# A change to a kernel

A Trainium2 kernel in raw Bass. Each change is traced through the code before it is run; then its result is given, and at the end why.

## The inputs

The reference program's inputs, by name, type and shape:

~~~text
x: float32 [8, 512, 256]
ctx_1024: float32 [8, 512, 256]
L0_attn_Wq: float32 [256, 256]
L0_attn_bq: float32 [256]
L0_attn_Wk: float32 [256, 256]
L0_attn_bk: float32 [256]
L0_attn_Wv: float32 [256, 256]
L0_attn_bv: float32 [256]
L0_attn_Wp: float32 [256, 256]
L0_attn_bp: float32 [256]
L0_xattn_W_Q: float32 [16, 256, 64]
L0_xattn_W_K: float32 [16, 256, 64]
L0_xattn_W_V: float32 [16, 256, 64]
L0_xattn_W_O: float32 [16, 64, 256]
L0_xattn_b_Q: float32 [16, 64]
L0_xattn_b_K: float32 [16, 64]
L0_xattn_b_V: float32 [16, 64]
L0_xattn_b_O: float32 [256]
L0_ffn_Wg: float32 [8, 256]
L0_ffn_W1: float32 [8, 512, 256]
L0_ffn_b1: float32 [8, 512]
L0_ffn_W2: float32 [8, 512, 256]
L0_ffn_b2: float32 [8, 512]
L0_ffn_W3: float32 [8, 256, 512]
L0_ffn_b3: float32 [8, 256]
~~~

## The kernel

This version passes the check below. Parts that the changes do not touch are left out, as marked.

~~~python
from contextlib import ExitStack
import numpy as np
import concourse.bass as bass
from concourse import mybir
F32 = mybir.dt.float32
F32R = mybir.dt.float32r
BF16 = mybir.dt.bfloat16
FP8 = mybir.dt.float8e4
U32 = mybir.dt.uint32
I32 = mybir.dt.int32
ALU = mybir.AluOpType
ACT = mybir.ActivationFunctionType
AX_X = mybir.AxisListType.X
P = 128
NB, SEQ, DIM = 8, 512, 256
TOK = NB * SEQ
TT = SEQ // P
DC = DIM // P
LIN_D = 16
HEADS, HD = 16, 64
PAIRS = HEADS // 2
INNER = HEADS * HD
UNITS = HEADS * TT
ORDER = (3, 0, 2, 1)
NE, FF, TOPK = 8, 512, 2
# ... lines 26 to 33 stand in the diff
DEPTH = 4
LOOK = 6
BUFS = 8
EPS = 1e-5
# ... lines 38 to 44 stand in the diff
    t = np.zeros((P, C_COLS), np.float32)
    t[:, C_IDENT:C_IDENT + P] = r == c
    t[:, C_TRI:C_TRI + P] = r < c
# ... lines 48 to 57 stand in the diff
    t[:, C_LANE + 6] = -0.5
    t[:, C_LANE + 7] = -0.5
    return t
def unit(u):
    return u // (2 * TT), ORDER[u // 2 % TT], u % 2
def at(i, per, k):
# ... lines 64 to 70 stand in the diff
class Round:
    def __init__(self, i, base, norms, own=True, tail=True, ahead=True):
        self.i, self.base = i, base
        self.own, self.tail, self.ahead = own, tail, ahead
        self.tail_norm, self.ahead_norm = norms, norms + (1 if tail else 0)
        self.table = sorted(TABLE_OWN * own + TABLE_TAIL * tail + TABLE_NEXT * ahead)
    def number(self, job, k=0):
        return self.base + [(j, n) for _, j, n in self.table if j not in "KQ"].index((job, k))
    def slot(self, u):
        return [(job, k) for s, job, k in self.table if s == u]
def in_bank7(table):
    return sum(job not in "KQ" for _, job, _ in table)
PER_ROUND = in_bank7(TABLE_OWN + TABLE_TAIL + TABLE_NEXT)
# ... lines 84 to 89 left out
    return Round(0, in_bank7(TABLE_NEXT), 1, tail=False)
# ... lines 91 to 94 left out
def epilogue():
    return Round(NB, NB * PER_ROUND - in_bank7(TABLE_TAIL), 2 * NB - 1, own=False, ahead=False)
PRODUCTS = NB * PER_ROUND
# ... lines 98 to 103 stand in the diff
            return ctx.enter_context(nc.sbuf_tensor(name, shape, dt))
        def sem(name):
            return ctx.enter_context(nc.semaphore(name))
        PS = ctx.enter_context(nc.psum_tensor("PS", [P, 8, 512], F32))
        cst = sb("cst", [P, C_COLS])
        ident = cst[:, C_IDENT:C_IDENT + P]
# ... lines 110 to 117 stand in the diff
        wOH, wOL = (w3L[:, 8 * SEQ + n * PAIRS * DIM:8 * SEQ + (n + 1) * PAIRS * DIM].rearrange("p (a b) -> p a b", b=DIM)
                    for n in range(2))
        hTH, hTL = (sb(name, [P, FF], F32R) for name in ("hTH", "hTL"))
        ARENA = 32 * 1024
        arena = sb("arena", [P, ARENA])
        used = [0, 0]
        def view(stage, *shape, dt=F32):
            n = int(np.prod(shape)) * (4 if dt in (F32, U32, I32) else 2 if dt == BF16 else 1) // 4
            a = used[stage]
            used[stage] += n
            assert used[stage] <= ARENA, used
            v = arena[:, a:a + n]
            if dt != F32:
                v = v.bitcast(dt)
            if len(shape) > 1:
                names = "abc"[:len(shape)]
                v = v.rearrange(f"p ({' '.join(names)}) -> p {' '.join(names)}",
                                **dict(zip(names[1:], shape[1:])))
            return v
# ... lines 137 to 163 left out
        PT = [view(0, TT, SEQ) for _ in range(4)]
        wO_raw = PT[0].rearrange("p a b -> p (a b)").rearrange("p (a b) -> p a b", b=DIM)
        stage_w = [prob[:, n * BUFS // 2:(n + 1) * BUFS // 2].rearrange("p a b -> p (a b)") for n in range(2)]
        w1_sb, w2_sb = view(1, NE * DC * FF), view(1, NE * DC * FF)
        w3_raw = w1_sb
# ... lines 169 to 197 stand in the diff
        xgT = view(1, 2, DIM)
        g_s, v_s = view(1, 2, FF), view(1, 2, FF)
        silu_s, h_s = view(1, 2, FF), view(1, 2, FF)
        yo = view(1, 2, DIM)
        used[1] = 0
# ... lines 203 to 205 left out
        s_const, s_wq, s_wlin, s_wo = sem("const_in"), sem("wq_in"), sem("lin_weights_in"), sem("wo_in")
        s_wraw = [sem(f"raw_weights_in{q}") for q in range(4)]
        s_w3, s_w12 = sem("w3_in"), sem("w12_in")
        s_wOH, s_wOL, r_w3h, r_w3l = sem("wO_rounded"), sem("wO_rest"), sem("w3_rounded"), sem("w3_rest")
        s_cb, s_wexp, s_wmag, s_wadd, s_wcvt = sem("consts_bf16"), sem("w_exponents"), sem("w_magic"), sem("w_added"), sem("w_rounded")
        s_nbQ, s_wscaled = sem("scaled_bQ"), sem("scaled_WQ")
        s_xT, s_xr, s_cT, s_x2out = sem("xT_in"), sem("x_rows_in"), sem("ctx_in"), sem("x2_out")
        p7, x7 = sem("bank7_mm"), sem("bank7_read")
        d_z = sem("Z_rest")
        p_kq, a_h, d_l = sem("KQ_mm"), sem("KQ_rounded"), sem("KQ_rest")
        p_s, p_t, p_z = sem("score_mm"), sem("probT_mm"), sem("z_mm")
        a_k, a_e, a_t = sem("k_exp_relu"), sem("exp_done"), sem("probT0_sb")
        d_kf, d_qf, d_ce, d_cm = sem("k_feat"), sem("q_feat"), sem("ctx_exponents"), sem("ctx_magic")
# ... lines 219 to 227 stand in the diff
        m_xt, m_xs, m_g, m_v, m_ht, m_o = sem("xgT_mm"), sem("xgT_sb"), sem("g_mm"), sem("v_mm"), sem("hT_mm"), sem("o_mm")
        m_hl, m_gb, m_vb, m_si_, m_h, m_hs, m_yo = sem("hT_rest"), sem("g_bias"), sem("v_bias"), sem("silu"), sem("h_sb"), sem("hT_sb"), sem("yo_sb")
        c_mix, c_sum, c_pre, c_st, c_mv, c_ve, c_rs, c_o = sem("mix_half"), sem("mix_plus_x2"), sem("mix_pre"), sem("mix_stats"), sem("mix_mv"), sem("mix_ve"), sem("mix_rstd"), sem("mix_out")
        s_passed = sem("waits_passed")
# ... lines 232 to 240 left out
        ds = bass.ds
# ... lines 242 to 244 left out
        def _(sp):
# ... lines 246 to 267 left out
            sp.dma_start(bQ_c, bQ.rearrange("(c p) -> p c", p=P), allow_slow_non_contiguous=True).then_inc(s_wo, 16)
# ... lines 269 to 274 stand in the diff
            sp.wait_ge(g_cq, 1)
# ... lines 276 to 286 left out
            sp.wait_ge(x7, last_round().number("V", PAIRS - 1) + 1)
# ... lines 288 to 299 left out
            sp.wait_ge(x7, PRODUCTS)
# ... lines 301 to 304 left out
            sp.dma_start(b3_b, b3.partition_broadcast(P)).then_inc(s_w12, 16)
# ... lines 306 to 311 stand in the diff
                a, n, h = i * GT * P, GT * P, i % DEPTH
                sp.dma_start(yy[:, h], y_d[a * TOPK:(a + n) * TOPK, :]
                             .rearrange("(a p j) d -> p a (j d)", p=P, j=TOPK)).then_inc(c_in[h], 16)
# ... lines 315 to 326 left out
        def _(pe):
            mm = nc.tensor.matmul
            B6, B7 = PS[:, 6, :], PS[:, 7, :]
# ... lines 330 to 341 left out
            def vTk(r):
# ... lines 343 to 390 left out
            def x2T(r, k):
                pe.wait_ge(d_x2, at(r.i, TT, 0))
                for t in range(TT):
                    last = nc.tensor.transpose(B7[:, t * P:(t + 1) * P], x1_s[:, t, k * P:(k + 1) * P], ident)
                return last
            def gate(r):
                for t in range(TT):
                    for k in range(DC):
# ... lines 399 to 404 stand in the diff
                    wait_past(pe, d_l, r.i, 2 * PAIRS, kq_events(job, k) - 1)
                    (proj_k if job == "K" else proj_q)(r, k).then_inc(p_kq, 1)
                    return
                if r.tail or r.number(job, k) > 0:
                    pe.wait_ge(x7, r.number(job, k))
                if job == "V":
                    last = proj_v(r, k)
                elif job == "wo":
                    last = out_rows(r, k)
                elif job == "x2T":
# ... lines 415 to 420 stand in the diff
                    last = kv_rows(r, k)
                elif job == "vTk":
                    last = vTk(r)
                elif job == "vTkWp":
# ... lines 425 to 430 left out
            def scores(r, u):
                p, t, _ = unit(u)
# ... lines 433 to 487 left out
            for u in range(0, LOOK, 2):
                scores(prologue(), UNITS + u)
# ... lines 490 to 492 left out
            run(last_round())
# ... lines 494 to 510 stand in the diff
                pe.wait_ge(m_in[h], at(nth, 16, 16))
                for k in range(DC):
                    last = nc.tensor.transpose(PS[:, 0, k * P:(k + 1) * P], xg[:, h, k * P:(k + 1) * P], ident)
# ... lines 514 to 530 left out
            def down(e, s, nth, h, bank_read, value):
                pe.wait_ge(bank_read, value)
                pe.wait_ge(m_hl, at(s, 1, 1))
                wH, wL = (w[:, ds(e * (FC * DIM), FC * DIM)] for w in (w3H, w3L))
                for f in range(FC):
                    for n, (h_part, w_part) in enumerate(((hTH, wH), (hTH, wL), (hTL, wH))):
# ... lines 537 to 543 stand in the diff
            up_g(e, *tile(0, 0))
# ... lines 545 to 547 left out
            with pe.Fori(0, (MOE_TILES - 1) // 2) as u:
# ... lines 549 to 560 left out
        def _(act):
            A = nc.scalar.activation
            B6, B7 = PS[:, 6, :], PS[:, 7, :]
# ... lines 564 to 633 left out
            act.wait_ge(p7, epilogue().number("wo", TT - 1) + 1)
            def round_w3(e):
                part = slice(e * FC * DIM, (e + 1) * FC * DIM)
                A(w3H[:, part], w3_raw[:, part], ACT.Copy).then_inc(r_w3h, 1)
            for e in range(NE // 2):
                round_w3(e)
            for _, job, k in epilogue().table:
                read(epilogue(), job, k)
                if (job, k) == ("x2T", 0):
# ... lines 643 to 656 stand in the diff
            def hidden(s, nth, h):
                act.wait_ge(m_ht, at(s, 1, 1))
                A(hTH[:, :], PS[:, 5, :], ACT.Copy).then_inc(m_hs, 1)
            silu(*tile(0, 0))
            with act.Fori(0, (MOE_TILES - 1) // 2) as u:
# ... lines 662 to 665 left out
            for i in range(GROUPS):
# ... lines 667 to 669 left out
                for t in range(GT):
                    A(zz[:, i % DEPTH, t, :], yy[:, i % DEPTH, t, 0:DIM], ACT.Copy,
                      scale=gates[:, 0, i * GT + t:i * GT + t + 1]).then_inc(c_mix, 1)
        @block.vector
        def _(ve):
            V = nc.vector
            def row_stats(t, pre, st, pre_done, value, done_st):
                ve.wait_ge(pre_done, value)
                V.bn_stats(st[:, t, 0:6], pre[:, t, :]).then_inc(done_st, 1)
            def mean_var(t, st, mvt, done_st, value, done_mv):
                wait_alone(ve, done_st, value)
# ... lines 681 to 687 stand in the diff
                    ve.wait_ge(a_h, at(r.i, 2 * PAIRS, kq_events(job, k)))
                    V.scalar_tensor_tensor(low[:, k % 2, :], B6, bias[:, k:k + 1], high[:, k % 2, :].bitcast(F32),
                                           ALU.add, ALU.subtract).then_inc(d_l, 1)
                    return
                if job == "wo":
# ... lines 693 to 695 left out
                ve.wait_ge(p7, r.number(job, k) + 1)
                if job == "V":
                    V.tensor_tensor(V_s[:, k % 2], B7.rearrange("p (a b) -> p a b", b=P),
                                    bV_b[:, k * P:(k + 1) * P].unsqueeze(1).to_broadcast([P, TT, P]), ALU.add).then_inc(x7, 1)
# ... lines 700 to 707 stand in the diff
                    V.tensor_tensor(bd_s, B7[:, 0:DIM].rearrange("p (a b) -> p a b", b=P),
                                    cst[:, C_BLOCK:C_BLOCK + P].unsqueeze(1).to_broadcast([P, DC, P]), ALU.mult).then_inc(x7, 1)
                else:
                    V.tensor_tensor(xr_s[:, 2 * k:2 * k + 2, :], B7.rearrange("p (a b) -> p a b", b=DIM),
                                    xr_s[:, 2 * k:2 * k + 2, :], ALU.add).then_inc(x7, 1)
            def q_feature(r, m):
                ve.wait_ge(x7, r.number("q", m) + 1)
                V.scalar_tensor_tensor(q_s[:, m, :], q_s[:, m, :], 1.0, rq_s, ALU.min, ALU.add).then_inc(d_qf, 1)
            def k_feature(r, t):
                ve.wait_ge(a_k, at(r.i, TT, TT + t + 1))
                V.scalar_tensor_tensor(kv_s[:, t, 0:DIM], ek_s, 1.0, rk_s, ALU.min, ALU.add).then_inc(d_kf, 1)
# ... lines 719 to 752 left out
            def row_min(r, u):
                n = (unit(u)[1] + 1) * P
                ve.wait_ge(p_s, at(r.i, UNITS, u + 1))
                b = u % BUFS
                wait_past(ve, p_t, r.i, UNITS, u - BUFS + 1)
                V.tensor_tensor_reduce(prob[:, b, 0:n], PS[:, u % 4, 0:n], cst[:, C_MASK + SEQ - n:C_MASK + SEQ], 1.0, 3.0 * FAR,
                                       ALU.add, ALU.min, smin[:, b:b + 1]).then_inc(d_min, 1)
            def row_inv(r, u):
                ve.wait_ge(a_e, at(r.i, UNITS, u + 1))
                V.reciprocal(sinv[:, u % BUFS:u % BUFS + 1], ssum[:, u % BUFS:u % BUFS + 1]).then_inc(d_inv, 1)
# ... lines 763 to 768 stand in the diff
                    if u + LOOK - 2 < UNITS or r.ahead:
                        row_inv(r, u + LOOK - 2)
                    for job, k in r.slot(u - 1):
                        if job not in ("K", "Q"):
# ... lines 773 to 777 left out
                    if e == 1:
                        ve.wait_ge(p_t, at(r.i, UNITS, u + 1))
                        V.tensor_copy(PT[2 * (p % 2) + 1][:, 0:t + 1, t * P:(t + 1) * P],
                                      PS[:, 5, 0:(t + 1) * P].rearrange("p (a b) -> p a b", b=P)).then_inc(d_t, 1)
# ... lines 782 to 792 left out
                    for job, k in r.slot(u - 3):
                        if job == "kv":
                            k_feature(r, k)
                    if r.tail and u == 11:
# ... lines 797 to 802 stand in the diff
                        lin_mean_var(r)
                    if r.ahead and u in (45, 46):
                        x1q_rows(r, u - 45)
                    if u in (22, 23):
# ... lines 807 to 812 stand in the diff
            def round_weights(n):
                _, wt, k, c = raw_w[n]
# ... lines 815 to 817 left out
                V.tensor_scalar(magic[:, m:m + 512].bitcast(U32), raw_bits[:, q:q + 512].bitcast(U32), 0x7F800000, None,
                                ALU.bitwise_and).then_inc(s_wexp, 1)
# ... lines 820 to 823 left out
                V.tensor_tensor(magic[:, m:m + 512], raw_bits[:, q:q + 512], magic[:, m + 512:m + 1024], ALU.add).then_inc(s_wadd, 1)
# ... lines 825 to 831 left out
            for n, (_, job, k) in enumerate(r.table):
# ... lines 833 to 854 left out
                if n + 1 == 2 * N_WRAW // 3:
                    ve.wait_ge(s_wcvt, n + 1)
                    V.tensor_scalar(wQ, wQ, -1.0 / HD ** 0.5, None, ALU.mult).then_inc(s_wscaled, 1)
            for u in range(LOOK):
                row_min(r, UNITS + u)
            for u in range(LOOK - 2):
                row_inv(r, UNITS + u)
            run(first_round())
# ... lines 863 to 880 stand in the diff
                V.tensor_tensor(w3L[:, part], w3_raw[:, part], w3H[:, part].bitcast(F32), ALU.subtract).then_inc(r_w3l, 1)
            r = epilogue()
            z_rest(r, -1)
            for _, job, k in r.table:
                if job == "gate":
# ... lines 886 to 921 stand in the diff
            while d < NE:
                V.tensor_copy(cb[:, 0:d], ca[:, 0:d])
# ... lines 924 to 974 stand in the diff
                ve.wait_ge(m_xt, at(s, 1, 1))
                V.tensor_copy(xgT[:, h, :], PS[:, 0, 0:DIM]).then_inc(m_xs, 1)
            def gate_bias(s, nth, h):
                e = expert_of(s)
                ve.wait_ge(m_g, at(s, 1, 1))
                V.tensor_tensor(g_s[:, h, :], PS[:, 1 + h, :], b1_b[:, ds(e * FF, FF)], ALU.add).then_inc(m_gb, 1)
            def hidden_rest(s, nth, h):
                ve.wait_ge(m_hs, at(s, 1, 1))
                V.tensor_tensor(hTL[:, :], PS[:, 5, :], hTH[:, :].bitcast(F32), ALU.subtract).then_inc(m_hl, 1)
# ... lines 984 to 1038 left out
        def _(po):
            G = nc.gpsimd
# ... lines 1041 to 1061 left out
            def context_subtract(r, n):
                if n == 0:
                    po.wait_ge(g_ca, at(r.i, 1, 2))
                    if r.own:
                        po.wait_ge(p7, r.number("V", PAIRS - 1) + 1)
                signal(G.tensor_tensor(quarter(cq_s, n), quarter(cT_s, n), quarter(qm_s, n), ALU.subtract), n, g_cq)
            def x1_plus_bias(r, n):
                if n == 0:
                    if not r.tail:
                        po.wait_ge(s_wo, 16 * 6)
                    po.wait_ge(d_x1, at(r.i, TT, TT))
                signal(G.tensor_tensor(x1_s[:, n, :], x1_s[:, n, :], bO_b, ALU.add), n, g_res2)
            def lin_rstd(r):
                wait_alone(po, d_mv, at(r.ahead_norm, TT, TT))
                rsqrt(rstd1, mv1, g_ve, at(r.ahead_norm, 1, 1), g_rs)
# ... lines 1077 to 1082 stand in the diff
                    wait_alone(po, d_inv, at(r.i, UNITS, u + 1))
                    b = u % BUFS
                    G.tensor_scalar(prob[:, b, 0:n], prob[:, b, 0:n], sinv[:, b:b + 1], 1.0, ALU.mult, ALU.mult).then_inc(g_n, 1)
                    if r.tail and u == 14:
# ... lines 1087 to 1090 left out
                        x_plus_bias(r, u - 36)
                    if r.ahead and u in range(40, 44):
# ... lines 1093 to 1098 stand in the diff
            for n in range(TT):
                x_plus_bias(prologue(), n)
# ... lines 1101 to 1105 left out
            run(first_round())
            for i in range(1, NB - 1):
# ... lines 1108 to 1122 stand in the diff
                wait_alone(po, m_yo, at(s, 1, 1))
                G.indirect_dma_start(out=y_d, out_offset=bass.IndirectOffsetOnAxis(ap=s_idx[:, h:h + 1], axis=0),
# ... lines 1125 to 1138 stand in the diff
            gather(*tile(0, 1))
            transposed(*tile(0, 0))
            gather(*tile(0, 2))
            for k in (1, 2):
                transposed(*tile(0, k))
                gather(*tile(0, k + 2))
                scatter(*tile(0, k - 1), first=k == 1, second=k == 2)
            with po.Fori(1, (MOE_TILES - 1) // 2) as u:
                for k in (1, 2):
                    transposed(*tile(u, k))
# ... lines 1149 to 1156 stand in the diff
            add_x2(0)
            add_x2(1)
            for i in range(GROUPS):
                if i + 2 < GROUPS:
                    add_x2(i + 2)
                po.wait_ge(c_mv, GT * (i + 1))
# ... lines 1163 to 1165 left out
def kernel(x, ctx_1024, L0_attn_Wq, L0_attn_bq, L0_attn_Wk, L0_attn_bk, L0_attn_Wv, L0_attn_bv, L0_attn_Wp, L0_attn_bp,
# ... lines 1167 to 1172 left out
    def cols(w):
# ... lines 1174 to 1190 left out
~~~

## The check

Each version is built for the chip and then run in the instruction-level simulator with its race detector on. The run must end, and the outputs must be finite and agree with the reference within bounds. A version can fail by a data race, a semaphore race, a deadlock, NaN or inf, wrong values, a read of memory that it has not written, or a refusal by the build. The simulator fills memory that was never written with NaN and refuses most reads of bytes that still belong to an earlier tile.

## Change 1, to the kernel above

~~~diff
--- before.py
+++ after.py
@@ -26,8 +26,11 @@
 FC = FF // P
 ROWTILES = TOK // P
 MOE_TILES = TOK * TOPK // P + NE - 1
-LIST_COLS = MOE_TILES + 2
-HOT = 8
+TILE_COLS = MOE_TILES + 2
+PAGES = TOK // P
+LIST_COLS = NE * PAGES + 1
+LIST_ROW = 512
+LIST_BITS = 9
 DUMP = TOK * TOPK
 GT = 2
 GROUPS = ROWTILES // GT
@@ -38,7 +41,8 @@
 FAR = 1e30
 C_IDENT, C_TRI, C_BLOCK, C_IOTA, C_LANE = 0, P, 2 * P, 3 * P, 4 * P
 C_CODE = C_LANE + 8
-C_MASK = C_CODE + ROWTILES
+C_BASE = C_CODE + ROWTILES * TOPK
+C_MASK = C_BASE + NE
 C_COLS = C_MASK + SEQ
 def constants():
     r, c = np.arange(P)[:, None], np.arange(P)[None, :]
@@ -48,10 +52,10 @@
     t[:, C_BLOCK:C_BLOCK + P] = r // LIN_D == c // LIN_D
     t[:, C_IOTA:C_IOTA + P] = c
     t[:, C_LANE] = np.arange(P)
-    t[:, C_LANE + 1] = DUMP + 1 + np.arange(P)
-    t[:, C_LANE + 2] = 2 * np.arange(P) + 1
-    t[:, C_LANE + 3] = 2 * np.arange(P) + 2
-    t[:, C_CODE:C_CODE + ROWTILES] = np.arange(ROWTILES)
+    t[:, C_LANE + 1] = DUMP + np.arange(P)
+    n = np.arange(ROWTILES * TOPK)[None, :]
+    t[:, C_CODE:C_CODE + ROWTILES * TOPK] = TOPK * (n // (TT * TOPK) * SEQ + n % TT * P + r) + n // TT % TOPK
+    t[:, C_BASE:C_BASE + NE] = np.arange(NE) * TOK
     t[:, C_MASK + SEQ - P:C_MASK + SEQ] = np.where(c > r, FAR, 0.0)
     t[:, C_LANE + 4] = -0.5
     t[:, C_LANE + 5] = -0.5
@@ -64,7 +68,7 @@
     return i * per + k
 TABLE_OWN = ([(2 * TT * p + 1, "V", p + 1) for p in range(PAIRS - 1)]
              + [(2 * TT * p + n, job, p + 2) for p in range(PAIRS - 2) for n, job in ((3, "K"), (6, "Q"))])
-TABLE_TAIL = [(3, "wo", 0), (4, "wo", 1), (6, "wo", 2), (8, "wo", 3), (15, "x2T", 0), (18, "x2T", 1), (21, "gate", 0)]
+TABLE_TAIL = [(3, "wo", 0), (4, "wo", 1), (6, "wo", 2), (8, "wo", 3), (15, "x2T", 0), (18, "x2T", 1), (21, "gate", 0), (34, "pre", 0)]
 TABLE_NEXT = [(12, "kv", 0), (13, "kv", 1), (19, "kv", 2), (20, "kv", 3), (23, "q", 0), (26, "q", 1), (28, "vTk", 0),
               (31, "vTkWp", 0), (38, "y", 0), (39, "y", 1), (51, "x1T", 0), (53, "x1T", 1),
               (52, "K", 0), (54, "Q", 0), (57, "V", 0), (59, "K", 1), (62, "Q", 1)]
@@ -98,6 +102,7 @@
 def decoder_kernel(nc, x, xT, cT, Wq, Wk, Wv, Wp, bq, bk, bv, bp, WQ, WK, WV, WO, bQ, bK, bV, bO,
                    WgT, W1T, b1, W2T, b2, W3T, b3, consts, out):
     x2_d = nc.dram_tensor("x2_rows", (TOK, DIM), F32, kind="Internal").ap()
+    list_d = nc.dram_tensor("slot_lists", (P * LIST_ROW, 1), U32, kind="Internal").ap()
     y_d = nc.dram_tensor("expert_rows", (DUMP + P, DIM), F32, kind="Internal").ap()
     with ExitStack() as ctx:
         def sb(name, shape, dt=F32):
@@ -110,8 +115,16 @@
         ident_b = sb("ident_b", [P, P], BF16)
         tri_b = sb("tri_b", [P, P], BF16)
         ones_b = sb("ones_b", [P, P], BF16)
-        logits = sb("logits", [P, ROWTILES, NE])
-        gates = sb("gates", [P, TOPK, ROWTILES])
+        logits, top, topi = sb("logits", [P, TT, NE]), sb("top", [P, TT, NE]), sb("topi", [P, TT, NE], U32)
+        gap, gates = sb("gap", [P, ROWTILES]), sb("gates", [P, TOPK, ROWTILES])
+        choice, hot = sb("choice", [P, TOPK, TT]), sb("hot", [P, TOPK, TT, NE])
+        both_b, pre = sb("both_b", [P, TT * NE], BF16), sb("pre", [P, 2, TT, NE])
+        running, before = sb("running", [P, TT + 1, NE]), sb("before", [P, TT, NE])
+        place, place_i = sb("place", [P, TOPK * TT]), sb("place_i", [P, TOPK * TT], I32)
+        lane_i, entry = sb("lane_i", [P, TOPK * TT], I32), sb("entry", [P, 2, TOPK * TT], U32)
+        code_u = sb("code_u", [P, ROWTILES * TOPK], U32)
+        lists, gather_l = sb("lists", [P, LIST_COLS], U32), sb("gather_l", [P, LIST_COLS], U32)
+        expert, column = sb("expert", [P, TILE_COLS], I32), sb("column", [P, TILE_COLS], I32)
         w3H, w3L = (sb(name, [P, NE * FC * DIM], F32R) for name in ("w3H", "w3L"))
         ZH, ZL = (w3H[:, n * PAIRS * SEQ:(n + 1) * PAIRS * SEQ].rearrange("p (a b) -> p a b", b=SEQ) for n in range(2))
         QH, QL, KH, KL = (w3L[:, n * 2 * SEQ:(n + 1) * 2 * SEQ].rearrange("p (a b) -> p a b", b=SEQ) for n in range(4))
@@ -169,29 +182,11 @@
         W2_EARLY = (EARLY - NE * DC * FF) // (DC * FF)
         b1_b, b2_b, b3_b = view(1, NE * FF), view(1, NE * FF), view(1, NE * DIM)
         mark = used[1]
-        top = view(1, ROWTILES, NE)
-        topi = view(1, ROWTILES, NE, dt=U32)
-        choice = view(1, TOPK, ROWTILES)
-        lane_hot = view(1, 2, HOT, P, dt=BF16)
-        used[1] -= 2 * HOT * P // 2
-        onehot = view(1, TOPK, ROWTILES * NE)
-        run_a, run_b = view(1, ROWTILES, NE), view(1, ROWTILES, NE)
-        both_b = view(1, ROWTILES * NE, dt=BF16)
-        before = view(1, ROWTILES, NE)
         etiles, etiles_i = view(1, NE), view(1, NE, dt=I32)
-        cum_a, cum_b = view(1, NE), view(1, NE)
-        slot = view(1, TOPK, ROWTILES)
-        slot_i, tile_i, lane_i = (view(1, TOPK * ROWTILES, dt=I32) for _ in range(3))
-        tile_f, lane_f = view(1, TOPK * ROWTILES), view(1, TOPK * ROWTILES)
-        past = view(1, LIST_COLS, NE)
-        used[1] -= LIST_COLS * NE
-        tile_hot, code_hot = view(1, 2, HOT, LIST_COLS), view(1, 2, HOT, 2 * LIST_COLS, dt=BF16)
-        hi_s, code, empty = view(1, LIST_COLS), view(1, LIST_COLS), view(1, LIST_COLS)
-        expert_f = view(1, LIST_COLS)
-        expert = sb("expert", [P, LIST_COLS], I32)
-        gather_l = sb("gather_l", [P, LIST_COLS], U32)
-        scatter_l = sb("scatter_l", [P, LIST_COLS], U32)
-        code_i = view(1, LIST_COLS, dt=I32)
+        cum_a, cum_b, spare = view(1, NE), view(1, NE), view(1, NE)
+        past, skipped = view(1, TILE_COLS, NE), view(1, TILE_COLS, NE)
+        expert_f, column_f = view(1, TILE_COLS), view(1, TILE_COLS)
+        gate_a, gate_b = view(1, ROWTILES), view(1, ROWTILES)
         used[1] = mark
         xg = view(1, 2, DIM)
         g_idx, s_idx = sb("g_idx", [P, 2], U32), sb("s_idx", [P, 2], U32)
@@ -219,9 +214,10 @@
         d_st, d_mv, d_x1, d_xq, d_x2 = sem("ln_stats"), sem("ln_mean_var"), sem("x1_rows"), sem("x1q_rows"), sem("x2_rows_sb")
         d_min, d_inv, d_t, a_z = sem("row_min"), sem("row_inv"), sem("probT1_sb"), sem("Z_rounded")
         g_ca, g_cq, g_res, g_ve, g_rs, g_n, g_res2 = sem("ctx_added"), sem("ctx_rounded"), sem("x_plus_bias"), sem("var_eps"), sem("rstd"), sem("prob_normed"), sem("x1_plus_bias")
-        r_d, r_e, r_pre, r_hot, r_list, r_tab = sem("route_dve"), sem("route_exp"), sem("prefix_mm"), sem("hot_ready"), sem("list_mm"), sem("tables_ready")
-        r_gap = sem("logit_gap")
-        r_lane, r_tile, r_low, r_high = sem("lane_hot"), sem("tile_hot"), sem("code_low"), sem("code_high")
+        r_d, r_e, r_hot, r_tab = sem("route_dve"), sem("route_exp"), sem("hot_ready"), sem("tables_ready")
+        r_gap, r_entry, r_map = sem("logit_gap"), sem("entries_ready"), sem("tile_map_ready")
+        s_empty, s_lists = sem("lists_empty"), sem("lists_in")
+        s_list = [sem(f"entries_out{h}") for h in range(2)]
         m_gi, m_si = sem("gather_idx"), sem("scatter_idx")
         m_in, m_out = [sem(f"tokens_in{h}") for h in range(2)], [sem(f"rows_out{h}") for h in range(2)]
         c_in, s_out = [sem(f"mix_in{h}") for h in range(DEPTH)], [sem(f"out_stored{h}") for h in range(2)]
@@ -269,6 +265,8 @@
             sp.dma_start(bK_c, bK.rearrange("(c p) -> p c", p=P), allow_slow_non_contiguous=True).then_inc(s_wo, 16)
             sp.dma_start(bV_b, bV.partition_broadcast(P)).then_inc(s_wo, 16)
             sp.dma_start(bO_b, bO.partition_broadcast(P)).then_inc(s_wo, 16)
+            sp.wait_ge(r_entry, 1)
+            sp.dma_start(list_d.rearrange("(p c) o -> p (c o)", c=LIST_ROW)[:, 0:LIST_COLS], lists[:, :]).then_inc(s_empty, 16)
             def store_x2(i):
                 sp.wait_ge(d_x2, at(i, TT, TT))
                 sp.dma_start(x2_d[ds(i * SEQ, SEQ), :].rearrange("(a p) d -> p a d", p=P), x1_s).then_inc(s_x2out, 16)
@@ -306,6 +304,9 @@
             for q in range(1, 4):
                 sp.wait_ge(r_w3l, (q + 1) * NE // 4)
                 load_w1(q * NE // 4, (q + 1) * NE // 4)
+            sp.wait_ge(s_list[0], 16 * ROWTILES * TOPK // 2)
+            sp.wait_ge(s_list[1], 16 * ROWTILES * TOPK // 2)
+            sp.dma_start(lists[:, :], list_d.rearrange("(p c) o -> p (c o)", c=LIST_ROW)[:, 0:LIST_COLS]).then_inc(s_lists, 16)
             sp.wait_ge(m_out[0], 16 * ((MOE_TILES + 1) // 2))
             sp.wait_ge(m_out[1], 16 * (MOE_TILES // 2))
             def load_mix(i):
@@ -399,6 +400,10 @@
                         last = mm(B7[:, t * NE:(t + 1) * NE], x2T_s[:, k, t * P:(t + 1) * P], wg[:, k, :],
                                   start=k == 0, stop=k == DC - 1)
                 return last
+            def prefix(r):
+                pe.wait_ge(r_hot, at(r.i, 1, 0))
+                mm(B7[:, 0:TT * NE], tri_b[:, :], both_b[:, :], start=True, stop=True)
+                return mm(B7[:, TT * NE:2 * TT * NE], ones_b[:, :], both_b[:, :], start=True, stop=True)
             def product(r, job, k):
                 if job in ("K", "Q"):
                     wait_past(pe, d_z, r.i, PAIRS, k - 2 + (PAIRS if k < 2 else 0))
@@ -415,6 +420,8 @@
                     last = x2T(r, k)
                 elif job == "gate":
                     last = gate(r)
+                elif job == "pre":
+                    last = prefix(r)
                 elif job == "q":
                     last = q_features(r, k)
                 elif job == "kv":
@@ -494,17 +501,6 @@
             weighted(epilogue(), -1)
             for _, job, k in epilogue().table:
                 product(epilogue(), job, k)
-            pe.wait_ge(r_hot, 1)
-            mm(PS[:, 0, 0:ROWTILES * NE], tri_b[:, :], both_b, start=True, stop=True)
-            mm(PS[:, 1, 0:ROWTILES * NE], ones_b[:, :], both_b, start=True, stop=True).then_inc(r_pre, 1)
-            for c in range(ROWTILES * TOPK // HOT):
-                pe.wait_ge(r_lane, c + 1)
-                pe.wait_ge(r_low, c + 1)
-                pe.wait_ge(r_high, c + 1)
-                for m in range(HOT):
-                    last = mm(PS[:, 2, 0:2 * LIST_COLS], lane_hot[:, c % 2, m, :], code_hot[:, c % 2, m, :],
-                              start=c == 0 and m == 0, stop=(c + 1) * HOT + m == ROWTILES * TOPK + HOT - 1)
-                last.then_inc(r_list, 1)
             def expert_of(s):
                 return pe.value_load(expert[0:1, ds(s, 1)], min_val=0, max_val=NE - 1)
             def tokensT(s, nth, h):
@@ -537,7 +533,7 @@
                         last = mm(PS[:, 6, 0:DIM], h_part[:, f * P:(f + 1) * P], w_part[:, f * DIM:(f + 1) * DIM],
                                   start=f == 0 and n == 0, stop=f == FC - 1 and n == 2)
                 last.then_inc(m_o, 1)
-            pe.wait_ge(r_tab, 1)
+            pe.wait_ge(r_map, 1)
             pe.wait_ge(s_w12, 16 * 9)
             tokensT(*tile(0, 0))
             e = expert_of(0)
@@ -643,14 +639,8 @@
                     round_w3(NE // 2)
             for e in range(NE // 2 + 1, NE):
                 round_w3(e)
-            for c in range(ROWTILES * TOPK // HOT):
-                low = C_LANE + 2 + c * HOT // ROWTILES
-                if c >= 2:
-                    act.wait_ge(r_list, c - 1)
-                act.wait_ge(r_tile, c + 1)
-                A(code_hot[:, c % 2, :, 0:LIST_COLS], tile_hot[:, c % 2], ACT.Copy, scale=cst[:, low:low + 1]).then_inc(r_low, 1)
             act.wait_ge(r_gap, 1)
-            A(gates[:, 1, :], choice[:, 0, :], ACT.Exp).then_inc(r_e, 1)
+            A(gates[:, 1, :], gap[:, :], ACT.Exp).then_inc(r_e, 1)
             def silu(s, nth, h):
                 act.wait_ge(m_gb, at(s, 1, 1))
                 A(silu_s[:, h, :], g_s[:, h, :], ACT.Silu).then_inc(m_si_, 1)
@@ -681,7 +671,7 @@
                 V.bn_aggr(mvt[:, t, :], st[:, t, 0:6]).then_inc(done_mv, 1)
             B6, B7 = PS[:, 6, :], PS[:, 7, :]
             def read(r, job, k):
-                if job not in ("K", "Q", "V", "wo", "gate", "kv", "vTk", "y"):
+                if job not in ("K", "Q", "V", "wo", "gate", "pre", "kv", "vTk", "y"):
                     return
                 if job in ("K", "Q"):
                     high, low, bias = (KH, KL, bK_c) if job == "K" else (QH, QL, nbQ)
@@ -700,8 +690,9 @@
                 elif job == "wo":
                     V.tensor_tensor(x1_s[:, k, :], B7[:, 0:DIM], x1_s[:, k, :], ALU.add).then_inc(x7, 1)
                 elif job == "gate":
-                    V.tensor_copy(logits[:, ds(r.i * TT - TT, TT), :], B7[:, 0:TT * NE].rearrange("p (a b) -> p a b", b=NE))\
-                     .then_inc(x7, 1)
+                    V.tensor_copy(logits[:, :, :], B7[:, 0:TT * NE].rearrange("p (a b) -> p a b", b=NE)).then_inc(x7, 1)
+                elif job == "pre":
+                    V.tensor_copy(pre[:, :, :, :], B7[:, 0:2 * TT * NE].rearrange("p (n a b) -> p n a b", n=2, b=NE)).then_inc(x7, 1)
                 elif job == "kv":
                     V.tensor_tensor(kv_s[:, k, :], B7, bkv_b, ALU.add).then_inc(x7, 1)
                 elif job == "vTk":
@@ -763,6 +754,47 @@
             def z_rest(r, p):
                 ve.wait_ge(a_z, at(r.i, PAIRS, p + 1))
                 V.tensor_tensor(ZL[:, p % PAIRS, :], B6, ZH[:, p % PAIRS, :].bitcast(F32), ALU.subtract).then_inc(d_z, 1)
+            step = [0]
+            def done(ins):
+                ins.then_inc(r_d, 1)
+                step[0] += 1
+                ve.wait_ge(r_d, step[0])
+            def best_two(r):
+                ve.wait_ge(x7, r.number("gate") + 1)
+                for t in range(TT):
+                    last = V.max(top[:, t, :], logits[:, t, :])
+                done(last)
+                for t in range(TT):
+                    last = V.max_index(topi[:, t, :], top[:, t, :], logits[:, t, :])
+                done(last)
+                first = (r.i - 1) * TT
+                V.tensor_tensor(gap[:, first:first + TT], top[:, :, 1], top[:, :, 0], ALU.subtract)
+                done(V.tensor_copy(choice[:, :, :], topi[:, :, 0:TOPK].rearrange("p t j -> p j t")))
+                iota_e = cst[:, C_IOTA:C_IOTA + NE].unsqueeze(1).to_broadcast([P, TT, NE])
+                for j in range(TOPK):
+                    last = V.tensor_tensor(hot[:, j], iota_e, choice[:, j, :].unsqueeze(2).to_broadcast([P, TT, NE]), ALU.is_equal)
+                done(last)
+                V.tensor_tensor(both_b[:, :], hot[:, 0].rearrange("p t e -> p (t e)"), hot[:, 1].rearrange("p t e -> p (t e)"),
+                                ALU.add).then_inc(r_hot, 1)
+            def places(r):
+                ve.wait_ge(x7, r.number("pre") + 1)
+                if r.i == 1:
+                    V.tensor_copy(running[:, 0, :], cst[:, C_BASE:C_BASE + NE])
+                else:
+                    done(V.tensor_copy(running[:, 0, :], running[:, TT, :]))
+                done(V.tensor_copy(running[:, 1:TT + 1, :], pre[:, 1]))
+                for t in range(TT):
+                    done(V.tensor_tensor(running[:, t + 1, :], running[:, t, :], running[:, t + 1, :], ALU.add))
+                done(V.tensor_tensor(before[:, :, :], running[:, 0:TT, :], pre[:, 0], ALU.add))
+                done(V.tensor_tensor(hot[:, :, :, :], hot[:, :, :, :], before[:, :, :].unsqueeze(1).to_broadcast([P, TOPK, TT, NE]),
+                                     ALU.mult))
+                done(V.tensor_reduce(place[:, :], hot[:, :, :, :].rearrange("p j t e -> p (j t) e"), AX_X, ALU.add))
+                done(V.tensor_copy(place_i[:, :], place[:, :]))
+                done(V.tensor_scalar(lane_i[:, :], place_i[:, :], P - 1, LIST_BITS, ALU.bitwise_and, ALU.logical_shift_left))
+                done(V.tensor_scalar(place_i[:, :], place_i[:, :], 7, None, ALU.logical_shift_right))
+                if r.i > 2:
+                    ve.wait_ge(s_list[r.i % 2], 16 * ((r.i - 1) // 2) * TOPK * TT)
+                V.tensor_tensor(entry[:, r.i % 2, :].bitcast(I32), place_i[:, :], lane_i[:, :], ALU.bitwise_or).then_inc(r_entry, 1)
             def run(r):
                 for u in range(UNITS):
                     p, t, e = unit(u)
@@ -797,6 +829,10 @@
                         out_mean_var(r)
                     if r.tail and u in (13, 14):
                         x2_rows(r, u - 13)
+                    if r.tail and u == 27:
+                        best_two(r)
+                    if r.tail and u == 37:
+                        places(r)
                     if r.ahead and u == 33:
                         context_magic(r)
                     if r.ahead and u == 42:
@@ -807,6 +843,8 @@
                         x1_rows(r, u - 22)
             ve.wait_ge(s_const, 16)
             V.tensor_copy(ident_b[:, :], ident).then_inc(s_cb, 1)
+            V.tensor_copy(code_u[:, :], cst[:, C_CODE:C_CODE + ROWTILES * TOPK])
+            V.tensor_copy(lists[:, :], cst[:, C_LANE + 1:C_LANE + 2].to_broadcast([P, LIST_COLS])).then_inc(r_entry, 1)
             V.memset(ones_b[:, :], 1.0).then_inc(s_cb, 1)
             V.tensor_copy(tri_b[:, :], cst[:, C_TRI:C_TRI + P]).then_inc(s_cb, 1)
             raw_bits, magic = stage_w[0], stage_w[1]
@@ -863,18 +901,6 @@
             for i in range(1, NB - 1):
                 run(middle_round(i))
             run(last_round())
-            step = [0]
-            def done(ins):
-                ins.then_inc(r_d, 1)
-                step[0] += 1
-                ve.wait_ge(r_d, step[0])
-            def best_two(a, b):
-                for t in range(a, b):
-                    last = V.max(top[:, t, :], logits[:, t, :])
-                done(last)
-                for t in range(a, b):
-                    last = V.max_index(topi[:, t, :], top[:, t, :], logits[:, t, :])
-                done(last)
             def w3_rest(e):
                 part = slice(e * FC * DIM, (e + 1) * FC * DIM)
                 ve.wait_ge(r_w3h, e + 1)
@@ -886,36 +912,23 @@
                     for e in range(NE):
                         w3_rest(e)
                 read(r, job, k)
+                if job == "gate":
+                    best_two(r)
+                    V.tensor_copy(gap[:, ROWTILES - TT:], gap[:, ROWTILES - TT:]).then_inc(r_gap, 1)
+                if job == "pre":
+                    places(r)
                 if job == "wo":
                     out_stats(r, k)
-                    if k < TT - 1:
-                        n = (ROWTILES - TT) // (TT - 1) + 1
-                        best_two(k * n, min((k + 1) * n, ROWTILES - TT))
                     if k == TT - 1:
                         out_mean_var(r)
                         x2_rows(r, 0)
                         x2_rows(r, 1)
-            ve.wait_ge(x7, PRODUCTS)
-            best_two(ROWTILES - TT, ROWTILES)
-            done(V.tensor_copy(choice, topi[:, :, 0:TOPK].rearrange("p t j -> p j t")))
-            iota_e = cst[:, C_IOTA:C_IOTA + NE].unsqueeze(1).to_broadcast([P, ROWTILES, NE])
-            hot = [onehot[:, j, :].rearrange("p (t e) -> p t e", e=NE) for j in range(TOPK)]
-            for j in range(TOPK):
-                done(V.tensor_tensor(hot[j], iota_e, choice[:, j, :].unsqueeze(2).to_broadcast([P, ROWTILES, NE]), ALU.is_equal))
-            V.tensor_tensor(both_b, onehot[:, 0, :], onehot[:, 1, :], ALU.add).then_inc(r_hot, 1)
-            ve.wait_ge(r_pre, 1)
-            done(V.tensor_copy(run_a, PS[:, 1, 0:ROWTILES * NE].rearrange("p (t e) -> p t e", e=NE)))
-            a, b = run_a, run_b
-            d = 1
-            while d < ROWTILES:
-                V.tensor_copy(b[:, 0:d, :], a[:, 0:d, :])
-                done(V.tensor_tensor(b[:, d:, :], a[:, d:, :], a[:, 0:ROWTILES - d, :], ALU.add))
-                a, b = b, a
-                d *= 2
-            done(V.tensor_scalar(etiles, a[:, ROWTILES - 1, :], float(P - 1), None, ALU.add))
+            done(V.tensor_tensor(cum_a, running[:, TT, :], cst[:, C_BASE:C_BASE + NE], ALU.subtract))
+            done(V.tensor_scalar(etiles, cum_a, float(P - 1), None, ALU.add))
             done(V.tensor_copy(etiles_i, etiles))
             done(V.tensor_scalar(etiles_i, etiles_i, 7, None, ALU.logical_shift_right))
             done(V.tensor_copy(etiles, etiles_i))
+            V.tensor_scalar(spare, etiles, -1.0, float(PAGES), ALU.mult, ALU.add)
             done(V.tensor_copy(cum_a, etiles))
             ca, cb = cum_a, cum_b
             d = 1
@@ -924,51 +937,24 @@
                 done(V.tensor_tensor(cb[:, d:], ca[:, d:], ca[:, 0:NE - d], ALU.add))
                 ca, cb = cb, ca
                 d *= 2
-            done(V.tensor_tensor(past, cst[:, C_IOTA:C_IOTA + LIST_COLS].unsqueeze(2).to_broadcast([P, LIST_COLS, NE]),
-                                 ca.unsqueeze(1).to_broadcast([P, LIST_COLS, NE]), ALU.is_ge))
+            iota_s = cst[:, C_IOTA:C_IOTA + TILE_COLS]
+            done(V.tensor_tensor(past, iota_s.unsqueeze(2).to_broadcast([P, TILE_COLS, NE]),
+                                 ca.unsqueeze(1).to_broadcast([P, TILE_COLS, NE]), ALU.is_ge))
+            V.tensor_tensor(skipped, past, spare.unsqueeze(1).to_broadcast([P, TILE_COLS, NE]), ALU.mult)
             done(V.tensor_reduce(expert_f, past, AX_X, ALU.add))
-            done(V.tensor_scalar(expert_f, expert_f, float(NE - 1), None, ALU.min))
-            done(V.tensor_copy(expert[:, :], expert_f))
-            done(V.tensor_tensor(cb, ca, etiles, ALU.subtract))
-            done(V.tensor_scalar(cb, cb, float(P), None, ALU.mult))
-            done(V.tensor_tensor(before, a, PS[:, 1, 0:ROWTILES * NE].rearrange("p (t e) -> p t e", e=NE), ALU.subtract))
-            done(V.tensor_tensor(before, before, PS[:, 0, 0:ROWTILES * NE].rearrange("p (t e) -> p t e", e=NE), ALU.add))
-            done(V.tensor_tensor(before, before, cb.unsqueeze(1).to_broadcast([P, ROWTILES, NE]), ALU.add))
-            for j in range(TOPK):
-                done(V.tensor_tensor(hot[j], hot[j], before, ALU.mult))
-                done(V.tensor_reduce(slot[:, j, :], hot[j], AX_X, ALU.add))
-            flat = slot.rearrange("p j t -> p (j t)")
-            done(V.tensor_copy(slot_i, flat))
-            done(V.tensor_scalar(tile_i, slot_i, 7, None, ALU.logical_shift_right))
-            done(V.tensor_scalar(lane_i, slot_i, P - 1, None, ALU.bitwise_and))
-            done(V.tensor_copy(tile_f, tile_i))
-            done(V.tensor_copy(lane_f, lane_i))
-            for c in range(ROWTILES * TOPK // HOT):
-                cols = slice(c * HOT, (c + 1) * HOT)
-                if c >= 2:
-                    ve.wait_ge(r_list, c - 1)
-                V.tensor_tensor(tile_hot[:, c % 2], cst[:, C_IOTA:C_IOTA + LIST_COLS].unsqueeze(1).to_broadcast([P, HOT, LIST_COLS]),
-                                tile_f[:, cols].unsqueeze(2).to_broadcast([P, HOT, LIST_COLS]), ALU.is_equal).then_inc(r_tile, 1)
-                V.tensor_tensor(lane_hot[:, c % 2], cst[:, C_IOTA:C_IOTA + P].unsqueeze(1).to_broadcast([P, HOT, P]),
-                                lane_f[:, cols].unsqueeze(2).to_broadcast([P, HOT, P]), ALU.is_equal).then_inc(r_lane, 1)
-            V.tensor_tensor(choice[:, 0, :], top[:, :, 1], top[:, :, 0], ALU.subtract).then_inc(r_gap, 1)
+            done(V.tensor_reduce(column_f, skipped, AX_X, ALU.add))
+            done(V.tensor_tensor(column_f, column_f, iota_s, ALU.add))
+            V.tensor_scalar(expert[:, :], expert_f, float(NE - 1), None, ALU.min)
+            V.tensor_scalar(column[:, :], column_f, float(LIST_COLS - 1), None, ALU.min).then_inc(r_map, 1)
+            ve.wait_ge(s_lists, 16)
+            V.tensor_scalar(gather_l[:, :], lists[:, :], DUMP - 1, 1, ALU.bitwise_and, ALU.logical_shift_right).then_inc(r_tab, 1)
             ve.wait_ge(r_e, 1)
-            done(V.tensor_scalar(gates[:, 0, :], gates[:, 1, :], 1.0, None, ALU.add))
-            done(V.reciprocal(slot[:, 0, :], gates[:, 0, :]))
-            done(V.tensor_copy(gates[:, 0, :], slot[:, 0, :]))
-            done(V.tensor_tensor(slot[:, 1, :], gates[:, 1, :], slot[:, 0, :], ALU.mult))
-            done(V.tensor_copy(gates[:, 1, :], slot[:, 1, :]))
-            ve.wait_ge(r_list, ROWTILES * TOPK // HOT)
-            done(V.tensor_copy(hi_s, PS[:, 2, LIST_COLS:2 * LIST_COLS]))
-            done(V.scalar_tensor_tensor(code, hi_s, float(TOPK * P), PS[:, 2, 0:LIST_COLS], ALU.mult, ALU.add))
-            done(V.tensor_scalar(empty, code, 0.0, cst[:, C_LANE + 1:C_LANE + 2], ALU.is_equal, ALU.mult))
-            done(V.tensor_scalar(hi_s, code, -1.0, 0.0, ALU.add, ALU.max))
-            done(V.tensor_tensor(empty, empty, code, ALU.add))
-            done(V.tensor_scalar(empty, empty, -1.0, None, ALU.add))
-            done(V.tensor_copy(scatter_l[:, :], empty))
-            done(V.tensor_copy(code_i, hi_s))
-            done(V.tensor_scalar(gather_l[:, :].bitcast(I32), code_i, 1, None, ALU.logical_shift_right))
-            V.tensor_copy(hi_s, expert_f).then_inc(r_tab, 1)
+            done(V.tensor_scalar(gate_a, gates[:, 1, :], 1.0, None, ALU.add))
+            done(V.reciprocal(gate_b, gate_a))
+            V.tensor_copy(gates[:, 0, :], gate_b)
+            done(V.tensor_tensor(gate_a, gates[:, 1, :], gate_b, ALU.mult))
+            V.tensor_copy(gates[:, 1, :], gate_a)
+            ve.wait_ge(r_map, 1)
             def expert_of(s):
                 return ve.value_load(expert[0:1, ds(s, 1)], min_val=0, max_val=NE - 1)
             def tokensT(s, nth, h):
@@ -1077,6 +1063,13 @@
             def out_rstd(r):
                 wait_alone(po, d_mv, at(r.tail_norm, TT, TT))
                 rsqrt(rstd, mv, g_ve, at(r.tail_norm, 1, 1), g_rs)
+            def list_entry(r, c):
+                if c == 0:
+                    po.wait_ge(r_entry, r.i + 1)
+                    po.wait_ge(s_empty, 16)
+                col = (r.i - 1) * TT * TOPK + c
+                G.indirect_dma_start(out=list_d, out_offset=bass.IndirectOffsetOnAxis(ap=entry[:, r.i % 2, c:c + 1], axis=0),
+                                     in_=code_u[:, col:col + 1], in_offset=None).then_inc(s_list[r.i % 2], 16)
             def run(r):
                 for u in range(UNITS):
                     n = (unit(u)[1] + 1) * P
@@ -1093,6 +1086,8 @@
                         context_add(r, u - 40)
                     if r.ahead and u == 45:
                         lin_rstd(r)
+                    if r.tail and u >= UNITS - TOPK * TT:
+                        list_entry(r, u - UNITS + TOPK * TT)
                     if r.ahead and u in (52, 53):
                         context_subtract(r, 2 * u - 104)
                         context_subtract(r, 2 * u - 103)
@@ -1108,15 +1103,19 @@
                 run(middle_round(i))
             run(last_round())
             out_rstd(epilogue())
+            for c in range(TOPK * TT):
+                list_entry(epilogue(), c)
+            def column_of(s):
+                return po.value_load(column[0:1, ds(s, 1)], min_val=0, max_val=LIST_COLS - 1)
             def gather(s, nth, h):
-                G.tensor_copy(g_idx[:, h:h + 1], gather_l[:, ds(s, 1)]).then_inc(m_gi, 1)
+                G.tensor_copy(g_idx[:, h:h + 1], gather_l[:, ds(column_of(s), 1)]).then_inc(m_gi, 1)
                 wait_alone(po, m_gi, at(s, 1, 1))
                 G.indirect_dma_start(out=xg[:, h, :], out_offset=None, in_=x2_d,
                                      in_offset=bass.IndirectOffsetOnAxis(ap=g_idx[:, h:h + 1], axis=0)).then_inc(m_in[h], 16)
             def scatter(s, nth, h, first=False, second=False):
                 if not (first or second):
                     po.wait_ge(m_out[h], nth * 16)
-                G.tensor_copy(s_idx[:, h:h + 1], scatter_l[:, ds(s, 1)]).then_inc(m_si, 1)
+                G.tensor_copy(s_idx[:, h:h + 1], lists[:, ds(column_of(s), 1)]).then_inc(m_si, 1)
                 po.wait_ge(m_si, at(s, 1, 1))
                 if not first:
                     po.wait_ge(m_out[1 - h], (nth + h) * 16)
@@ -1125,14 +1124,7 @@
                                      in_=yo[:, h, :], in_offset=None).then_inc(m_out[h], 16)
             def transposed(s, nth, h):
                 po.wait_ge(m_xt, at(s, 1, 1))
-            for c in range(ROWTILES * TOPK // HOT):
-                first = C_CODE + c * HOT % ROWTILES
-                if c >= 2:
-                    po.wait_ge(r_list, c - 1)
-                po.wait_ge(r_tile, c + 1)
-                G.tensor_tensor(code_hot[:, c % 2, :, LIST_COLS:], tile_hot[:, c % 2],
-                                cst[:, first:first + HOT].unsqueeze(2).to_broadcast([P, HOT, LIST_COLS]),
-                                ALU.mult).then_inc(r_high, 1)
+            po.wait_ge(r_map, 1)
             po.wait_ge(r_tab, 1)
             po.wait_ge(s_x2out, 16 * NB)
             gather(*tile(0, 0))
@@ -1149,8 +1141,8 @@
                     gather(*tile(u, k + 2))
                     scatter(*tile(u, k - 1))
             scatter(*tile(0, MOE_TILES - 1))
-            po.wait_ge(m_in[0], 16 * ((LIST_COLS + 1) // 2))
-            po.wait_ge(m_in[1], 16 * (LIST_COLS // 2))
+            po.wait_ge(m_in[0], 16 * ((TILE_COLS + 1) // 2))
+            po.wait_ge(m_in[1], 16 * (TILE_COLS // 2))
             def add_x2(i):
                 po.wait_ge(c_mix, GT * (i + 1))
                 G.tensor_tensor(zz[:, i % DEPTH], zz[:, i % DEPTH], xx[:, i % DEPTH], ALU.add).then_inc(c_sum, 1)
~~~

### Trace

1. The diff, hunk by hunk.
   - Constants: `TILE_COLS` = 71 + 2 = 73, `PAGES` = 32, `LIST_COLS` = 257, `LIST_ROW` = 512.
   - `constants()`: 64 codes and 8 bases; `C_LANE + 1` becomes `DUMP + p`.
   - Table: job "pre" at slot 34. DRAM: `list_d`. SBUF: `logits` shrinks; `hot`, `pre`, `running`, `entry`, `lists`, `column` and others are added. Arena: scratch after `mark` is rebuilt.
   - Semaphores: `r_pre`, `r_list` and four hot ones go; `r_entry`, `r_map`, `s_empty`, `s_lists`, `s_list[2]` come.
   - SP: a fill of `list_d` and a load back. : `prefix` in bank 7; the old prefix and list matmuls in banks 0 to 2 go. ACT: the `code_hot` products go; Exp reads `gap`.
   - DVE: `best_two` at u=27, `places` at u=37, a new tile map, shorter gate arithmetic. Pool: `list_entry` at u=56..63, and `column_of`.

2. Code values. Column n = (i-1)*8 + j*4 + t gives `n // 8 * 512 + n % 4 * 128 + r`, the token, times 2, plus `n // 4 % 2` = j. For i=1, c=5: n=5, t=1, j=1, so code = 2*(128+r)+1. Pool uses `col = (r.i - 1) * TT * TOPK + c`, and `place` is laid out `(j t)`. These agree. The mix load uses `(a p j)`, the same order.

3. Places. `tri_b` is r<c, so `pre[:,0]` counts earlier lanes and `pre[:,1]` holds totals. In round 1 `running[:,0]` = e*4096; each later slot adds one total; `before[t]` = `running[t]` + prefix. Is the round carry right? Round 2 copies `running[:, TT]` to slot 0 and waits before slots 1..4 are overwritten. Yes. The highest place is 32767, exact in fp32. The entry is (place & 127) << 9 | place >> 7, at most 65024 + 255 = 65279, below 65536 rows. The shift and the or are integer operations, which the Trainium skill (DVE scalar operands, raw-bit mode) calls exact.

4. Tile map. `spare` = 32 - tiles(e). For tile s in expert e, column = s + sum of spare over passed experts = 32e + (s - tiles before e). When all eight are passed it is s + 256 - total, at least 256, clamped to 256. Column 256 gets only the initial `DUMP + p`, because pages end at 255. `gather_l` = (value & 8191) >> 1 gives token ids, and p>>1 for dump lanes. Both are in range.

5. Bank 7 order. Slot 34 is free of other table entries (OWN has 33 and 35, where 35 is K in bank 6). `number` and `PER_ROUND` follow the table; the epilogue base subtracts the larger TAIL, so its "pre" is product `PRODUCTS - 1`. PE waits `x7` for the previous product, then `r_hot` >= i. `best_two` increments `r_hot` once per round for rounds 1..8: 1, 4, 8 at i=1, 4, 8. In the epilogue "gate" is read and `best_two` runs before DVE waits on "pre". No cycle. The two matmuls are single `start=True` groups on disjoint columns with nothing accumulated afterwards, so clearing the bits of the bank is harmless under the Trainium skill's PSUM page.

6. Does ACT's reader ignore "pre"? Its lines are left out and the diff does not touch them, so this stays open. The DVE branch `elif job == "pre"` increments `x7` exactly once.

7. Reuse of `both_b`, `hot`, `logits`. Round i+1 writes `both_b` after DVE waited `p7` for round i's "pre", when PE has read it. `hot`, `pre` and `running` belong to DVE, with `done` after each dependent result. The unwaited write `running[:, 0, :]` at i=1 is followed by a waited later DVE instruction before the first add. The Trainium skill's VectorE page says a semaphore or one intervening op removes the stale read; here there are both.

8. `r_entry`: 1 from `lists`, then one per `places`. `list_entry` waits i+1: 2 for i=1, 9 for i=8. `code_u` is written before `lists` in the DVE queue, so it is covered. `entry` slots: i=3 waits `s_list[1]` >= 16*1*8 = 128, the eight DMAs of i=1. i=4 waits 128 on `s_list[0]`, i=5 waits 256, i=8 waits 16*3*8 = 384 (i = 2, 4, 6). No newer DMA on that semaphore can be in flight, since Pool first needs the new `r_entry`. The SP totals are 16*32 = 512 each, which is 4 rounds * 8 * 16.

9. Do the eight scatters of a round collide? Nothing orders them against each other. Places are unique per (token, choice), since both choices of a token differ in expert and ranks are cumulative. Their 4-byte targets are disjoint. The old `scatter` serializes itself, but its dump rows really repeat across tiles. Here no dump index is scattered. The DMA page mentions read-modify-write below 512 B; it does not say neighbours are lost for plain copies. A detector that took all of `list_d` as written would object; the printed lines do not show that.

10. `list_d` and `lists`. SP fills columns 0..256 after `r_entry` >= 1, and Pool waits `s_empty` 16. SP reloads after both totals, which follow `s_empty` through Pool, so the load into `lists` comes after the fill has read it. DVE waits `s_lists`, writes `gather_l`, raises `r_tab`; Pool waits it before using either. Every byte loaded was written.

11. Arena aliases. `gate_a` sits at floats 1354..1386 past `mark` and `gate_b` at 1386..1418. They are used after `r_tab`, when Pool may already gather. Does the gather hit them? `xg` is 0..512. `xgT` is 512..1024 and `g_s` 1024..2048, both written by DVE itself behind waits: `xgT` after its wait on `r_map`, `g_s` after its wait on `m_g`, which PE raises only after `m_xs`, the increment of a DVE copy behind the gate arithmetic. `etiles` and `past` under `xg` are last read before `r_map`. This closes. PE writes bank 0 after `m_in`, which lies behind `r_map` and `r_tab`; the old reads of banks 0 to 2 are gone along with their writers.

12. Gates. `gap` is filled per round; the last four columns are rewritten in place with `r_gap` after all eight. ACT computes exp, DVE waits `r_e`. g0 = 1/(1+x), g1 = x*g0. The last copy into `gates[:, 1, :]` has no increment, but DVE itself reads `gates[:, 1, :]` only in the mix, behind every expert tile, and its waits there cover the copy.

13. Space. Arena 131072, `w3H`/`w3L` 65536, `hTH`/`hTL` 4096, `cst` 4416, the three bf16 tiles 768: 205888. Routing tiles: 384 + 128 + 256 + 32 + 256 + 64 + 256 + 160 + 128 + 64 + 32 + 64 + 256 + 2056 + 584 = 4720, giving 210608. About 212,800 bytes can be used, so about 2,200 remain for `g_idx`, `s_idx` and any unseen `sb`. Growth is about 2.7 KB. The full total cannot be formed.

14. Registers and loads. `column_of` uses `value_load` on Pool after `wait_ge(r_map, 1)`, in the form PE uses for `expert`, bounds 0..256. `expert` is written just before `column` in the same queue, and DVE itself waits `r_map`. SP's wait on `s_list` stands after the weight loads, so PE's `s_w12` is not blocked by it.

15. Weighing. No printed line yields a wrong index, an unmet wait or an unordered overlap. The riskiest new access is the group of unordered scatters into `list_d`; unique places, from `running` plus prefix, close it. Residual risk lies in the space margin, ACT's unseen reader and the treatment of scatters by the detector. The forecast is a pass.

Verdict before the run: it passes the check (chance of passing: 70 in 100).

### Result

The version passed the check. It also gave the right result on a Trainium2 chip.

## Why change 1 passed

A near version failed with a semaphore race:

~~~text
SemaphoreRace: DVE (I-12911) waits for semaphore $165 entries_out >= 128, which can be met by Pool (I-16657) (incremented it to 16), Pool (I-16663) (incremented it to 32), Pool (I-16669) (incremented it to 48), Pool (I-16675) (incremented it to 64), Pool (I-16681) (incremented it to 80), Pool (I-16687) (incremented it to 96), Pool (I-16693) (incremented it to 112), Pool (I-16699) (incremented it to 128) and also by Pool (I-16908) (incremented it to 144), Pool (I-16914) (incremented it to 160), Pool (I-16920) (incremented it to 176), Pool (I-16926) (incremented it to 192), Pool (I-16932) (incremented it to 208), Pool (I-16938) (incremented it to 224), Pool (I-16944) (incremented it to 240), P [cut]
~~~

From that version to this one:

~~~diff
--- before.py
+++ after.py
@@ -217,5 +217,6 @@
         r_d, r_e, r_hot, r_tab = sem("route_dve"), sem("route_exp"), sem("hot_ready"), sem("tables_ready")
         r_gap, r_entry, r_map = sem("logit_gap"), sem("entries_ready"), sem("tile_map_ready")
-        s_empty, s_list, s_lists = sem("lists_empty"), sem("entries_out"), sem("lists_in")
+        s_empty, s_lists = sem("lists_empty"), sem("lists_in")
+        s_list = [sem(f"entries_out{h}") for h in range(2)]
         m_gi, m_si = sem("gather_idx"), sem("scatter_idx")
         m_in, m_out = [sem(f"tokens_in{h}") for h in range(2)], [sem(f"rows_out{h}") for h in range(2)]
@@ -304,5 +305,6 @@
                 sp.wait_ge(r_w3l, (q + 1) * NE // 4)
                 load_w1(q * NE // 4, (q + 1) * NE // 4)
-            sp.wait_ge(s_list, 16 * ROWTILES * TOPK)
+            sp.wait_ge(s_list[0], 16 * ROWTILES * TOPK // 2)
+            sp.wait_ge(s_list[1], 16 * ROWTILES * TOPK // 2)
             sp.dma_start(lists[:, :], list_d.rearrange("(p c) o -> p (c o)", c=LIST_ROW)[:, 0:LIST_COLS]).then_inc(s_lists, 16)
             sp.wait_ge(m_out[0], 16 * ((MOE_TILES + 1) // 2))
@@ -792,5 +794,5 @@
                 done(V.tensor_scalar(place_i[:, :], place_i[:, :], 7, None, ALU.logical_shift_right))
                 if r.i > 2:
-                    ve.wait_ge(s_list, 16 * (r.i - 2) * TOPK * TT)
+                    ve.wait_ge(s_list[r.i % 2], 16 * ((r.i - 1) // 2) * TOPK * TT)
                 V.tensor_tensor(entry[:, r.i % 2, :].bitcast(I32), place_i[:, :], lane_i[:, :], ALU.bitwise_or).then_inc(r_entry, 1)
             def run(r):
@@ -1068,5 +1070,5 @@
                 col = (r.i - 1) * TT * TOPK + c
                 G.indirect_dma_start(out=list_d, out_offset=bass.IndirectOffsetOnAxis(ap=entry[:, r.i % 2, c:c + 1], axis=0),
-                                     in_=code_u[:, col:col + 1], in_offset=None).then_inc(s_list, 16)
+                                     in_=code_u[:, col:col + 1], in_offset=None).then_inc(s_list[r.i % 2], 16)
             def run(r):
                 for u in range(UNITS):
~~~

The easiest place to break is the reuse of `entry[:, r.i % 2, :]`. Before DVE overwrites a half, the eight indirect DMAs that took their indices from it two rounds earlier must have finished.

The near version waited on one `s_list` for `16 * (r.i - 2) * TOPK * TT`, which is 128 at `r.i` = 3. The message says that the eight increments up to 128 can meet that wait, and later Pool increments from 144 up can too. These are round 2's, since round 3's lie behind the `r_entry` increment that follows this wait, and nothing makes round 2's DMAs wait for round 1's to complete. The Trainium skill's page on DMA bandwidth and descriptors warns that two DMAs in flight on one semaphore can fill each other's count.

This version increments `s_list[r.i % 2]` and waits there for `16 * ((r.i - 1) // 2) * TOPK * TT`: 128 at rounds 3 and 4, 256 at 5 and 6, 384 at 7 and 8. Each value is the full total of the earlier rounds of that parity. The next increment on that semaphore lies behind `po.wait_ge(r_entry, r.i + 1)`, and DVE raises `r_entry` only after passing the wait. SP waits for 512 on each, the full 32 DMAs.

The message shows the fault: an increment that the wait did not count is safe only when it is ordered after the wait or after the increments that the wait counted, and round 2's are ordered after neither; the skill page gives the chip's reason.

The trace in hindsight. The forecast was right. Step 8 decided it: it counted each parity's total and found that no newer DMA on that semaphore can be in flight, because "Pool first needs the new `r_entry`". Step 15 ranked the unordered scatters as riskiest, but the near run's fault was in the wait that step 8 closed. The pass settles the space margin in step 13 and, for the simulator, the detector's view of the scatters in step 9. The correct chip run supports the result for its data only. Steps 6 and 13 rested on left-out lines, ACT's reader and the unseen buffers, and said so.

To carry over. When a double-buffered index tile feeds asynchronous DMAs, check for each reuse wait whether DMAs of the other buffer can raise the same semaphore without being ordered after the wait or after the increments it counts. If they can, give each buffer its own semaphore, and check that the wait asks for the full total and that the next increment lies behind the waiting instruction or behind the increments it counts.
